# A change to a kernel

A Trainium2 kernel in raw Bass. Each change is traced through the code before it is run; then its result is given, and at the end why.

## The inputs

From the reference program:

~~~python
kernel_name = 'mk_xattn_seq_d2_seqx_r8_a694d0'
~~~

The reference program's inputs, by name, type and shape:

~~~text
x: float32 [16, 256, 128]
ctx_1024: float32 [16, 1601, 128]
mask_BxSxS_ik0: int32 [16, 256, 256]
mask_BxSxS2_if1: int32 [16, 256, 1601]
L0_xattn_sa_wq: float32 [128, 128]
L0_xattn_sa_bq: float32 [128]
L0_xattn_sa_wk: float32 [128, 128]
L0_xattn_sa_bk: float32 [128]
L0_xattn_sa_wv: float32 [128, 128]
L0_xattn_sa_bv: float32 [128]
L0_xattn_sa_wo: float32 [128, 128]
L0_xattn_sa_bo: float32 [128]
L0_xattn_ca_wq: float32 [128, 128]
L0_xattn_ca_bq: float32 [128]
L0_xattn_ca_wk: float32 [128, 128]
L0_xattn_ca_bk: float32 [128]
L0_xattn_ca_wv: float32 [128, 128]
L0_xattn_ca_bv: float32 [128]
L0_xattn_ca_wo: float32 [128, 128]
L0_xattn_ca_bo: float32 [128]
L0_xattn_ln1_g: float32 [128]
L0_xattn_ln1_b: float32 [128]
L0_xattn_ln2_g: float32 [128]
L0_xattn_ln2_b: float32 [128]
L0_xattn_ln3_g: float32 [128]
L0_xattn_ln3_b: float32 [128]
L0_xattn_router_w: float32 [128, 8]
L0_xattn_router_b: float32 [8]
L0_xattn_e_w1: float32 [8, 128, 512]
L0_xattn_e_b1: float32 [8, 512]
L0_xattn_e_w2: float32 [8, 512, 128]
L0_xattn_e_b2: float32 [8, 128]
L1_xattn_norm1_w: float32 [128]
L1_xattn_norm2_w: float32 [128]
L1_xattn_norm3_w: float32 [128]
L1_xattn_sa_wq: float32 [128, 128]
L1_xattn_sa_wk: float32 [128, 128]
L1_xattn_sa_wv: float32 [128, 128]
L1_xattn_sa_wo: float32 [128, 128]
L1_xattn_ca_wq: float32 [128, 128]
L1_xattn_ca_wk: float32 [128, 128]
L1_xattn_ca_wv: float32 [128, 128]
L1_xattn_ca_wo: float32 [128, 128]
L1_xattn_gate_w: float32 [8, 128]
L1_xattn_exp_w1: float32 [8, 512, 128]
L1_xattn_exp_w2: float32 [8, 128, 512]
L1_xattn_sh_w1: float32 [512, 128]
L1_xattn_sh_w2: float32 [128, 512]
~~~

## The kernel

This version passes the check below. Parts that the changes do not touch are left out, as marked.

~~~python
from contextlib import ExitStack
from dataclasses import dataclass, field
import numpy as np
import concourse.bass as bass
from concourse import mybir
F32 = mybir.dt.float32
F32R = mybir.dt.float32r
BF16 = mybir.dt.bfloat16
I32 = mybir.dt.int32
U32 = mybir.dt.uint32
ALU = mybir.AluOpType
ACT = mybir.ActivationFunctionType
AX = mybir.AxisListType.X
B, S, D, SK = 16, 256, 128, 1601
H, HD = 16, 8
P = 128
QT = S // P
HG = 4
NG = H // HG
GR = HG * HD
QROWS = 3 * GR
HP = 32
ROWS = 3 * HD
MROW = ROWS
VW = HD + 1
VCOLS = H * VW
VPAD = HP - VW
E0, E1, FF, TOPK = 8, 8, 512, 2
NF = FF // P
EPS = 1e-5
BIG = 2.0 ** 100
SCALE = float(1.0 / np.sqrt(np.float32(HD)))
KT = 13
KP = 7
BANK = 512
CHUNK = 404
LEAD = 2
CHUNKS = ((0, 399, 798, 1197), (0, 404, 793, 1197))
EXPERT_SLOTS = 2
LAST = 2 * B
def spans(n, step):
    return [(a, min(step, n - a)) for a in range(0, n, step)]
def wide(ap, n):
    return ap.unsqueeze(1).to_broadcast([ap.shape[0], n, ap.shape[1]])
# ... lines 45 to 59 left out
    n: int = 0
    ring: int = 0
    slot: int = 0
    prior: object = None
    beat: list = field(default_factory=list)
    led: bool = False
COST = {"SC": 0.2, "WV": 0.42, "MC": 0.1, "MS": 0.8, "SS": 0.35, "WS": 0.85, "QP": 1.75, "KC": 1.6, "VC": 1.4,
        "EF": 0.87, "ES": 1.8, "OT": 0.9, "OPT": 0.45, "OPM": 0.3, "XT": 0.45, "EBT": 0.3, "EBM": 0.3, "RT": 0.2,
        "NC": 0.45, "NS": 0.45, "SV": 0.5}
LATER = {"XT": 1.5, "RM1": 1.5, "LN1": 1.5, "RM2": 3.5, "LN2": 4.0, "OT": 2.0, "OPT": 1.5, "OPM": 1.0, "RT": 3.0,
         "R2": 3.0, "R3": 3.0, "EBT": 1.5, "EBM": 1.0, "NS": 1.5, "ML": 8.0}
D_RING = ("QP", "SV", "MS", "NS", "MC", "NC", "OT", "OPM", "KC", "VC", "RT", "EBM", "ES")
A_RING = ("XT", "SS", "WS", "SC", "OPT", "EBT", "EF")
def cost_of(item):
    if isinstance(item, list):
        return sum(cost_of(x) for x in item)
    return item.k0 if item.kind == "PAUSE" else COST.get(item.kind, 0.05)
def spaced(steps):
    return [(x, cost_of(x) + (0 if isinstance(x, list) else LATER.get(x.kind, 0))) for x in steps]
def weave(*lists):
    keyed = []
    for which, (begin, end, steps) in enumerate(lists):
        timed = spaced(steps)
        total, done = sum(cost for _, cost in timed), 0.0
        for x, cost in timed:
            keyed.append((begin + (end - begin) * (done + cost_of(x) / 2) / total, which, len(keyed), x))
            done += cost
    return [x for _, _, _, x in sorted(keyed, key=lambda k: k[:3])]
def flat(order):
    out = []
    for x in order:
        out += x if isinstance(x, list) else [x]
    return [x for x in out if x.kind != "PAUSE"]
def beat_of(steps):
    steps[0].beat = steps
    for x in steps[1:]:
        x.led = True
    return steps
def key_tiles(x):
    return [2 * x.i, 2 * x.i + 1] if not x.last else [2 * x.i]
class Plan:
    def __init__(self):
        self.at = {}
        self.waiting, self.ahead = [], []
    def make(self, kind, needs="", **more):
        step = Step(kind, **more)
        step.of = {name: self.at[name] for name in needs.split() if name in self.at}
        return step
    def put(self, name, *args, **more):
        step = self.make(*args, **more)
        self.at[name] = step
        return step
    def pause(self, us):
        return [Step("PAUSE", k0=us)]
    def loads(self, l, p, batch):
        return [self.put("x_in", "LX", "x_in_read", l=l, batch=batch), self.put("ctx", "CL", "ctx_read", batch=batch)]
    def self_masks(self, p, batch):
        out = []
        for i in range(2):
            out += self.mask(p, i, batch)
            self.at["mself"] = out[-1]
            if "ss" in self.at:
                out[-1].of["ss"] = self.at["ss"]
        return out
    def cross_masks(self, p, batch):
        out = []
        for i in range(2, 7):
            out += self.mask(p, i, batch)
            self.at["mcross", p] = out[-1]
        return out
    def mask(self, p, i, batch):
        load = self.put("words", "ML", p=p, i=i, batch=batch)
        if "mask" in self.at:
            load.of["mask"] = self.at["mask"]
        return [load, self.put("mask", "MK", "words", p=p, i=i)]
# ... lines 135 to 183 left out
    def keys(self, l, p):
        out = []
        for c, (k0, kn) in enumerate(spans(SK, 2 * BANK)):
            step = self.put("kl", "KC", "ctx", l=l, c=c, k0=k0, kn=kn, p=p)
            if c == 0:
                step.of.update({("moved", g): self.at.get(("moved", g)) for g in range(NG)})
            out.append(step)
        return out
    def values(self, l, p):
        out = []
        for i in (0, 6, 12):
            out.append(self.put(("vc", p), "VC", "ctx", l=l, i=i, last=i == 12, p=p))
        self.at["ctx_read"] = out[-1]
        return out
    def move_keys(self, g):
        return [self.put(("moved", g), "KD", "kl sc", g=g)]
# ... lines 200 to 214 left out
    def maximum_rows(self, l, p, g):
        return [self.put("nr", "NR", "mc", l=l, p=p, g=g, c=4 if l == 0 else 2),
                self.put(("nc", g), "NC", "nr", l=l, p=p, g=g)]
# ... lines 218 to 237 left out
    def attention(self, t):
        out = []
        for g in range(NG):
            for kp in range(KP):
                ahead = t * NG + g + (1 if kp < KP - LEAD else 2)
                if (kp - (KP - LEAD)) % KP == 0 and ahead < B * 2 * NG:
                    self.ahead = self.maxima(ahead // NG // B, ahead // NG % 2, ahead % NG)
                for pair in (0, 2):
                    sums, steps = self.scores(t // B, t % 2, g, kp, pair)
                    count = 2 if kp == 1 else 1
                    if ahead < B * 2 * NG:
                        steps += [self.ahead.pop(0) for _ in range(count)]
                    out.append(sums + beat_of(steps))
                if kp == KP - LEAD - 1 and ahead < B * 2 * NG:
                    rows = self.maximum_rows(ahead // NG // B, ahead // NG % 2, ahead % NG)
                    out.append(rows[0])
                elif kp == KP - LEAD and ahead - 1 < B * 2 * NG:
                    out.insert(len(out) - 1, rows[1])
            if t + 1 < LAST:
                out += self.move_keys(g)
        return out
    def first_maxima(self):
        out = self.maxima(0, 0, 0)
        out += self.maximum_rows(0, 0, 0)
        self.ahead = self.maxima(0, 0, 1)
        return out + [self.ahead.pop(0) for _ in range(2 * LEAD)]
    def last_sums(self):
        out = []
        while self.waiting:
            out += self.waiting.pop(0)
        return out
    def output(self, l, p):
        out = [self.put("otc", "OT", "wv", l=l, role="e", p=p), self.put("optc", "OPT", "otc", l=l, role="e", p=p),
               self.put("xe", "OPM", "optc", l=l, role="e", p=p)]
        out[-1].of["mid"] = self.at.get(("mid", p))
        out[-1].of["stored"] = self.at.get(("stored", p))
        return out
# ... lines 275 to 313 left out
    def hidden(self, l, p, e):
        out = []
        for half in range(2):
            step = self.put(("hidden", e), "EF", "xeT", l=l, p=p, i=e, c=half)
            step.of["load"] = self.at["load", 0, e]
            out.append(step)
        self.at["free", 0, e % EXPERT_SLOTS] = step
        return out
    def expert_out(self, l, p, e):
        step = self.make("ES", "xe comb", l=l, p=p, i=e)
        step.of["hidden"] = self.at["hidden", e]
        step.of["load"] = self.at["load", 1, e]
        self.at["xe"] = self.at["free", 1, e % EXPERT_SLOTS] = step
        return [step]
    def load_expert(self, l, e, part):
        step = self.put(("load", part, e), "EL", l=l, i=e, j=part)
        step.of["free"] = self.at.get(("free", part, e % EXPERT_SLOTS))
        return [step]
    def store(self, p, batch):
        return [self.put(("stored", p), "ST", "xe", p=p, batch=batch)]
def numbered(order):
    of_kind, rings = {}, {"d": [], "a": []}
    slots = {"d": 2, "a": 3}
    moved, loaded, groups, tanhs = {}, {}, 0, 0
    place = {id(x): i for i, x in enumerate(order)}
    for x in order:
        x.n = of_kind.get(x.kind, 0)
        of_kind[x.kind] = x.n + 1
        ring = "d" if x.kind in D_RING else "a" if x.kind in A_RING else None
        if ring:
            before, size = rings[ring], slots[ring]
            x.ring, x.slot = len(before), len(before) % size
            x.prior = before[-size] if len(before) >= size else None
            before.append(x)
        if x.kind == "KD":
            x.c = moved[x.g] = moved.get(x.g, 0) + 1
        elif x.kind == "EL":
            x.slot = x.i % EXPERT_SLOTS
            x.c = loaded.get((x.j, x.slot), 0)
            loaded[x.j, x.slot] = x.c + 1
        elif x.kind == "WV":
            x.c = groups
            groups += x.last
        elif x.kind == "EF" and x.l == 1:
            x.j, tanhs = tanhs, tanhs + 1
        x.of = {k: v for k, v in x.of.items() if v is not None and id(v) in place}
        assert all(place[id(v)] < place[id(x)] for v in x.of.values()), (x.kind, [v.kind for v in x.of.values()])
    return order
# ... lines 362 to 380 left out
        for g in range(NG):
            side += [(0.5, 0.52, plan.move_keys(g))]
        return flat(weave(*side, (0.75, 1.0, plan.first_maxima())))
    if t == LAST:
        return flat(plan.last_sums() + weave(*side))
    return flat(weave((0, 1, plan.attention(t)), *side))
NAMES = ("d_made", "d_read", "a_made", "a_read", "sums_made", "sums_read", "qx_split", "q_made", "maxima_made",
         "ln_step", "ln_var", "ln_root", "ln_scaled", "scaled", "rm_var", "rm_root", "rm_done", "rt_step", "rt_read", "rt_first",
         "rt_exp", "rt_second", "rt_gate", "rt_done", "bias_added", "silu_done", "key_high", "rows_inverted",
         "masks_made", "x_loaded", "ctx_loaded", "words_loaded")
MOVES = HG * 3
class Count:
    def __init__(self, sem):
        self.sem, self.n = sem, 0
    def mark(self, instruction):
        instruction.then_inc(self.sem, 1)
        self.n += 1
def nth(x):
    return x.n + 1
def in_ring(x):
    return x.ring + 1
def head_rows(j, n):
    return slice(HP * j, HP * j + n)
def probs_of(T, x):
    return T["probs_c"][(x.g * KP + x.i) % 2]
def wait_made(engine, M, x):
    if x.kind in D_RING:
        engine.wait_ge(M["d_read"], in_ring(x))
    elif x.kind in A_RING:
        engine.wait_ge(M["a_read"], in_ring(x))
    elif x.kind == "LX":
        engine.wait_ge(M["x_loaded"], 16 * nth(x))
    elif x.kind == "LN2":
        engine.wait_ge(M["ln_scaled"], nth(x))
    elif x.kind == "RM2":
        engine.wait_ge(M["rm_done"], nth(x))
    elif x.kind == "RS":
        engine.wait_ge(M["bias_added"], nth(x))
def wait_empty(pe, M, x):
    if x.prior:
        pe.wait_ge(M["d_read" if x.kind in D_RING else "a_read"], in_ring(x.prior))
        if x.prior.kind == "EF" and x.prior.l == 1:
            pe.wait_ge(M["silu_done"], x.prior.j + 1)
    return x.slot
def tensor_program(pe, T, M, order):
    for x in order:
        if x.led:
            continue
        if x.kind in D_RING:
            tile = T["d"][wait_empty(pe, M, x)]
        elif x.kind in A_RING:
            tile = T["a"][wait_empty(pe, M, x)]
        if x.kind == "XT":
            source = {"s": T["tmp_s"] if x.l else T["x_in"], "c": T["tmp_s"] if x.l else T["mid"][x.p],
                      "e": T["tmp_e"] if x.l else T["xe"][x.p]}[x.role]
            for made in x.of.values():
                wait_made(pe, M, made)
            for qt in range(QT):
                last = pe.transpose(tile[:, qt * P:(qt + 1) * P], source[:, qt, :], T["ident"][:])
            last.then_inc(M["a_made"], 1)
        elif x.kind == "QP":
            source = T["xT_c" if x.i == 2 else "xT_s"]
            pe.wait_ge(M["a_read"], in_ring(x.of["xc" if x.i == 2 else "xs"]))
            for g in range(NG):
                last = pe.matmul(tile[:, g * S:(g + 1) * S], T["w_pad"][:, x.l, x.i, g, :], source[:], start=True,
                                 stop=True)
            last.then_inc(M["d_made"], 1)
        elif x.kind == "SV":
            pe.wait_ge(M["a_read"], in_ring(x.of["xs"]))
            for kt in range(QT):
                last = pe.matmul(tile[:, kt * VCOLS:(kt + 1) * VCOLS], T["xT_s"][:, kt * P:(kt + 1) * P],
                                 T["w_val"][:, x.l, 0, :], start=True, stop=True)
            last.then_inc(M["d_made"], 1)
        elif x.kind in ("MS", "SS"):
            maxima = [y for y in x.beat if y.kind == "MS"]
            scores = [y for y in x.beat if y.kind == "SS"]
            for y in maxima:
                if y.g == 0 and y.j == 2:
                    pe.wait_ge(M["q_made"], nth(y.of["qs"]))
                    pe.wait_ge(M["q_made"], nth(y.of["ks"]))
                    if "mself" in y.of:
                        pe.wait_ge(M["masks_made"], nth(y.of["mself"]))
                mask = (T["mself_q"] if y.l else T["causal_q"])[:].rearrange("p a b -> p (a b)")
                for h in range(2):
                    pe.matmul(tile[:, h * BANK:(h + 1) * BANK], T["ident_b"][:], mask, start=True, stop=False)
            for y in scores:
                if y is not x:
                    wait_empty(pe, M, y)
                if y.j == 0:
                    pe.wait_ge(M["d_read"], in_ring(y.of["ns"]))
                mask = (T["mself_k"] if y.l else T["causal_k"])[:].rearrange("p a b -> p (a b)")
                pe.matmul(T["a"][y.slot][:], T["ident_b"][:], mask, start=True, stop=False)
# ... lines 473 to 487 left out
        elif x.kind in ("NS", "NC"):
# ... lines 489 to 507 left out
        elif x.kind in ("MC", "SC"):
# ... lines 509 to 523 left out
            for half in range(2):
                for y in scores:
# ... lines 526 to 531 left out
                                     start=not y.l, stop=not y.l or ends)
                    if ends:
                        last.then_inc(M["a_made"], 1)
                for y in maxima[half:half + 1]:
                    d = T["d"][wait_empty(pe, M, y) if y is not x else y.slot]
                    if "q" in y.of:
                        pe.wait_ge(M["q_made"], nth(y.of["q"]))
                    if "moved" in y.of:
                        pe.wait_ge(M["kc_moved", y.g], 16 * MOVES * y.of["moved"].c)
                    for h in range(2):
                        j, k0 = (y.j + h, y.k0) if y.l == 0 else (y.j, y.k0 + h * CHUNK)
                        rows = head_rows(j, ROWS)
                        last = pe.matmul(d[:, h * BANK:h * BANK + CHUNK],
                                         T["qc"][y.p][rows, y.g, y.i * P:(y.i + 1) * P],
                                         T["kc"][rows, y.g, k0:k0 + CHUNK], start=True, stop=True)
                    last.then_inc(M["d_made"], 1)
        elif x.kind == "WV":
            if x.j == 0:
                if "vc" in x.of:
                    pe.wait_ge(M["d_read"], in_ring(x.of["vc"]))
                if x.c >= 2:
                    pe.wait_ge(M["sums_read"], x.c - 1)
            if "sc" in x.of:
                pe.wait_ge(M["a_read"], in_ring(x.of["sc"]))
            acc = T["sums"][:, x.g % 2 * S:(x.g % 2 + 1) * S]
            half = x.j % 2 * S
# ... lines 558 to 591 left out
                last = pe.matmul(tile[:, k0:k0 + kn], T["w_key"][:, x.l, :], T["ctxT"][:, x.k0 + k0:x.k0 + k0 + kn],
                                 start=True, stop=True)
# ... lines 594 to 626 left out
        elif x.kind == "ES":
            load, hid = x.of["load"], T["hidden"][x.i % 2]
            pe.wait_ge(M["expert_loaded", 1, load.slot], 16 * (load.c + 1))
            if x.l == 0:
                pe.wait_ge(M["a_read"], in_ring(x.of["hidden"]))
            else:
                pe.wait_ge(M["silu_done"], x.of["hidden"].j + 1)
            for qt in range(QT):
                for f in range(NF):
                    last = pe.matmul(tile[:, qt * D:(qt + 1) * D], hid[:, f, qt * P:(qt + 1) * P],
                                     T["w_back"][load.slot][:, f * D:(f + 1) * D], start=f == 0, stop=f == NF - 1)
            last.then_inc(M["d_made"], 1)
def vector_program(dve, T, M, order):
    ln, rt = Count(M["ln_step"]), Count(M["rt_step"])
    for x in order:
        tile = T["d"][x.slot] if x.kind in D_RING else None
        rows = T["rows"]
        if x.kind in D_RING:
            dve.wait_ge(M["d_made"], in_ring(x))
        if x.kind == "QP":
            if x.n >= 1:
                dve.wait_ge(M["q_made"], x.n)
            dve.tensor_tensor(T["q_sum"][:], tile[:].rearrange("p (g s) -> p g s", g=NG),
                              T["b_pad"][:, x.l, x.i, :].unsqueeze(2).to_broadcast([P, NG, S]),
                              ALU.add).then_inc(M["d_read"], 1)
        elif x.kind == "SV":
            n = QT * VCOLS
            dve.tensor_tensor(T["vs"][:, 0:n].rearrange("p (k v) -> p k v", k=QT),
                              tile[:, 0:n].rearrange("p (k v) -> p k v", k=QT), wide(T["b_val"][:, x.l, 0, :], QT),
                              ALU.add).then_inc(M["d_read"], 1)
        elif x.kind == "MS":
            maxima = T["nm_s"][:].rearrange("p q (j r) -> p j q r", j=HG)
            dve.tensor_reduce(maxima[:, x.j:x.j + 2, :, MROW], tile[:].rearrange("p (h q k) -> p h q k", h=2, q=QT),
                              AX, ALU.max, negate=True).then_inc(M["d_read"], 1)
        elif x.kind in ("NS", "NC"):
            q = T["qs"] if x.kind == "NS" else T["qc"][x.p]
            dve.tensor_tensor(q[:, x.g, :], tile[:, 0:S], q[:, x.g, :].bitcast(F32), ALU.add).then_inc(M["d_read"], 1)
        elif x.kind == "MC":
            if x.l == 0:
                done = dve.tensor_reduce(T["chunk_max"][:, x.g % 2, x.i, x.j:x.j + 2, x.c],
                                         tile[:].rearrange("p (h n) -> p h n", h=2)[:, :, 0:CHUNK], AX, ALU.max)
            else:
                if "mask" in x.of:
                    dve.wait_ge(M["masks_made"], nth(x.of["mask"]))
                both = tile[:].rearrange("p (h n) -> p h n", h=2)[:, :, 0:CHUNK]
                mask = T["mcross_q"][x.p][:, x.i, x.k0:x.k0 + 2 * CHUNK].rearrange("p (h n) -> p h n", h=2)
# ... lines 673 to 677 left out
            dve.tensor_reduce(T["nm_c"][:].rearrange("p q (j r) -> p q j r", j=HG)[:, :, :, MROW],
                              T["chunk_max"][:, x.g % 2, :, :, 0:x.c], AX, ALU.max, negate=True).then_inc(M["maxima_made"], 1)
# ... lines 680 to 743 left out
        elif x.kind in ("RT", "R2", "R3"):
# ... lines 745 to 755 left out
                    dve.tensor_copy(lg[:], logits).then_inc(M["d_read"], 1)
# ... lines 757 to 797 left out
            dve.tensor_tensor(flat, tile[:, 0:QT * D], flat, ALU.add).then_inc(M["d_read"], 1)
# ... lines 799 to 813 left out
def scalar_program(act, T, M, order):
    for x in order:
        tile = T["a"][x.slot] if x.kind in A_RING else None
        if x.kind in A_RING:
# ... lines 818 to 840 left out
        elif x.kind == "EBT":
            act.activation(T["combT"][:], tile[0:E0, 0:S], ACT.Copy).then_inc(M["a_read"], 1)
        elif x.kind == "EF" and x.l == 0:
            for half in range(2):
                f = 2 * x.c + half
                done = act.activation(T["hidden"][x.i % 2][:, f, :], tile[:, half * S:(half + 1) * S], ACT.Gelu,
                                      bias=T["b_hid"][:, x.i, f:f + 1])
            done.then_inc(M["a_read"], 1)
        elif x.kind == "EF":
            act.activation(T["hidden"][x.i % 2][:, 2 * x.c:2 * x.c + 2, :].rearrange("p a b -> p (a b)"), tile[:],
                           ACT.Tanh, scale=0.5).then_inc(M["a_read"], 1)
def normalized(T, x):
    if x.l == 0:
        return T["mid"][x.p] if x.role == "s" else T["xe"][x.p]
    return T["x_in"] if x.i == 8 else T["mid"][x.p] if x.i == 9 else T["xe"][x.p]
def pool_program(pool, T, M, order):
    scaled = Count(M["scaled"])
    for x in order:
        if x.kind == "QP":
            dest = T["qs"] if x.i == 0 else T["ks"] if x.i == 1 else T["qc"][x.p]
            pool.wait_ge(M["d_read"], in_ring(x))
            pool.tensor_scalar(T["q_high"][:], T["q_sum"][:], T["low_rows"][:, int(x.i == 1):int(x.i == 1) + 1], 1.0,
                               ALU.mult, ALU.mult).then_inc(M["qx_split"], 1)
            pool.wait_ge(M["qx_split"], nth(x))
            pool.tensor_tensor(dest[:], T["q_sum"][:], T["q_high"][:].bitcast(F32),
                               ALU.subtract).then_inc(M["q_made"], 1)
        elif x.kind == "RS":
            value, row = (T["x_in"], 0) if x.role == "s" else (T["mid"][x.p], 1)
            turned = x.of["xs" if x.role == "s" else "xc"]
            for made in x.of.values():
                if made is not turned:
                    wait_made(pool, M, made)
            pool.wait_ge(M["a_made"], in_ring(turned))
            pool.tensor_tensor(value[:], value[:], wide(T["rows"][:, row, :], QT),
                               ALU.add).then_inc(M["bias_added"], 1)
        elif x.kind == "LN1":
            pool.wait_ge(M["ln_var"], nth(x))
            pool.tensor_tensor(T["rstd_" + x.role][:], T["mean_var_" + x.role][:, :, 1], T["halves"][:],
                               ALU.pow).then_inc(M["ln_root"], 1)
        elif x.kind == "LN2":
            value = normalized(T, x)
            mean_var, rstd = T["mean_var_" + x.role], T["rstd_" + x.role]
            pool.wait_ge(M["ln_root"], nth(x))
            for qt in range(QT):
                scaled.mark(pool.tensor_scalar(value[:, qt, :], value[:, qt, :], mean_var[:, qt, 0:1],
                                               rstd[:, qt:qt + 1], ALU.subtract, ALU.mult))
            pool.wait_ge(scaled.sem, scaled.n)
            scaled.mark(pool.tensor_tensor(value[:], value[:], wide(T["rows"][:, x.i, :], QT), ALU.mult))
            pool.wait_ge(scaled.sem, scaled.n)
            pool.tensor_tensor(value[:], value[:], wide(T["rows"][:, x.i + 1, :], QT),
                               ALU.add).then_inc(M["ln_scaled"], 1)
        elif x.kind == "RM1":
            pool.wait_ge(M["rm_var"], QT * nth(x))
            pool.tensor_tensor(T["rstd_" + x.role][:], T["mean_var_" + x.role][:, :, 1], T["halves"][:],
                               ALU.pow).then_inc(M["rm_root"], 1)
        elif x.kind == "RM2":
            value, tmp, rstd = normalized(T, x), T["tmp_" + x.role], T["rstd_" + x.role]
            pool.wait_ge(M["rm_root"], nth(x))
            for qt in range(QT):
                scaled.mark(pool.tensor_scalar(tmp[:, qt, :], value[:, qt, :], rstd[:, qt:qt + 1], 1.0, ALU.mult,
                                               ALU.mult))
            pool.wait_ge(scaled.sem, scaled.n)
            pool.tensor_tensor(tmp[:], tmp[:], wide(T["rows"][:, x.i, :], QT), ALU.mult).then_inc(M["rm_done"], 1)
def sync_program(sp, T, M, order, t, out):
    for x in order:
        if x.kind == "LX":
            source = out if x.l else t["x"]
            if "x_in_read" in x.of:
                sp.wait_ge(M["d_read"], in_ring(x.of["x_in_read"]))
            sp.dma_start(T["x_in"][:], source[bass.ds(x.batch, 1)].rearrange("a (q p) d -> (a p) q d", p=P)
                         ).then_inc(M["x_loaded"], 16)
        elif x.kind == "CL":
            if "ctx_read" in x.of:
                sp.wait_ge(M["d_made"], in_ring(x.of["ctx_read"]))
            sp.dma_start(T["ctxT"][:], t["ctxT"][bass.ds(x.batch, 1)].rearrange("a p n -> (a p) n")
                         ).then_inc(M["ctx_loaded"], 16)
        elif x.kind == "KD":
            sp.wait_ge(M["d_read"], in_ring(x.of["kl"]))
            if "sc" in x.of:
                sp.wait_ge(M["a_made"], in_ring(x.of["sc"]))
            for j in range(HG):
                head = x.g * GR + j * HD
                for part, source in enumerate((T["k_hi"], T["k_lo"], T["k_hi"])):
# ... lines 924 to 926 left out
        elif x.kind == "ML":
# ... lines 928 to 930 left out
            if "mask" in x.of:
                sp.wait_ge(M["masks_made"], nth(x.of["mask"]))
            sp.dma_start(view, mask_source(t, x.i, bass.ds(x.batch, 1))).then_inc(M["words_loaded"], 16)
        elif x.kind == "EL":
            if "free" in x.of:
                sp.wait_ge(M["d_made" if x.j else "a_made"], in_ring(x.of["free"]))
            sp.dma_start(T["w_back" if x.j else "w_in"][x.slot][:],
                         t["experts"][x.l * E0 + x.i, :, x.j * FF:(x.j + 1) * FF]
                         ).then_inc(M["expert_loaded", x.j, x.slot], 16)
        elif x.kind == "ST":
            wait_made(sp, M, x.of["xe"])
            sp.dma_start(out[bass.ds(x.batch, 1)].rearrange("a (q p) d -> (a p) q d", p=P), T["xe"][x.p][:]
                         ).then_inc(M["stored"], 16)
    for g in range(NG):
        moved = [x for x in order if x.kind == "KD" and x.g == g]
        if moved:
            sp.wait_ge(M["kc_moved", g], 16 * MOVES * len(moved))
    for kind, name in (("LX", "x_loaded"), ("CL", "ctx_loaded"), ("ML", "words_loaded"), ("ST", "stored")):
        count = sum(x.kind == kind for x in order)
        if count:
            sp.wait_ge(M[name], 16 * count)
MASK_FULL = SK // P
def mask_tile(T, x):
    if x.i < 2:
        return (T["mself_q"], T["mself_k"])[x.i][:]
    if x.i < 4:
        return T["mcross_q"][x.p][:, x.i - 2:x.i - 1, :]
    if x.i < 6:
        return T["mcross_k"][x.p][:, (x.i - 4) * 6:(x.i - 3) * 6, :]
    return T["mcross_k"][x.p][0:SK - MASK_FULL * P, MASK_FULL:MASK_FULL + 1, :]
def mask_source(t, i, b):
    if i < 2:
        return t[("mself", "mselfT")[i]][b].rearrange("a (q p) k -> (a p) q k", p=P)
    if i < 4:
        return t["mcross"][b, (i - 2) * P:(i - 1) * P, :].rearrange("a p k -> p a k")
    if i < 6:
        return t["mcrossT"][b, (i - 4) * 6 * P:(i - 3) * 6 * P, :].rearrange("a (q p) k -> (a p) q k", p=P)
    return t["mcrossT"][b, MASK_FULL * P:SK, :].rearrange("a p k -> p a k")
def build(nc, t, out):
    with ExitStack() as ctx:
        program(ctx, nc, t, out)
def program(ctx, nc, t, out):
    pe, dve, act, pool, sp = nc.tensor, nc.vector, nc.scalar, nc.gpsimd, nc.sync
    def sb(name, shape, dtype=F32):
        return ctx.enter_context(nc.sbuf_tensor(name, shape, dtype))
    def psum(name, shape):
        return ctx.enter_context(nc.psum_tensor(name, shape, F32))
    def pair(name, shape, dtype=F32):
        return [sb(f"{name}{n}", shape, dtype) for n in range(2)]
    T = {
        "ident": sb("ident", [P, P]), "ident_b": sb("ident_b", [P, P], BF16), "iota": sb("iota", [P, E0]),
        "causal_q": sb("causal_q", [P, QT, S], BF16), "causal_k": sb("causal_k", [P, QT, S], BF16),
        "w_pad": sb("w_pad", [P, 2, 3, NG, P]), "b_pad": sb("b_pad", [P, 2, 3, NG]),
        "low_rows": sb("low_rows", [P, 2]), "w_key": sb("w_key", [P, 2, D]), "w_val": sb("w_val", [P, 2, 2, VCOLS]),
        "w_out": sb("w_out", [P, 2, 2, D]), "b_k": sb("b_k", [P, 2]), "b_val": sb("b_val", [P, 2, 2, VCOLS]),
        "rows": sb("rows", [P, 11, D]), "router": sb("router", [P, 2, E0]), "router_b": sb("router_b", [P, E0]),
        "b_hid": sb("b_hid", [P, E0, NF]), "b_eo": sb("b_eo", [E0, D]), "halves": sb("halves", [P, 2]),
        "ctxT": sb("ctxT", [P, SK]), "k_hi": sb("k_hi", [P, SK], F32R), "k_lo": sb("k_lo", [P, SK], F32R),
        "mask_words": sb("mask_words", [P, SK], I32), "kc": sb("kc", [P, NG, SK], F32R),
        "vc": pair("vc", [P, KT * VCOLS + VPAD]), "vs": sb("vs", [P, QT * VCOLS + VPAD]),
        "qs": sb("qs", [P, NG, S], F32R), "ks": sb("ks", [P, NG, S], F32R), "qc": pair("qc", [P, NG, S], F32R),
        "q_sum": sb("q_sum", [P, NG, S]), "q_high": sb("q_high", [P, NG, S], F32R),
        "mself_q": sb("mself_q", [P, QT, S], BF16), "mself_k": sb("mself_k", [P, QT, S], BF16),
        "mcross_q": pair("mcross_q", [P, QT, SK], BF16), "mcross_k": pair("mcross_k", [P, KT, S], BF16),
        "probs_c": pair("probs_c", [P, HG, BANK]), "probs_s": sb("probs_s", [P, HG, BANK]),
        "hidden": pair("hidden", [P, NF, S]), "w_in": pair("w_in", [P, FF]),
        "w_back": pair("w_back", [P, NF * D]),
        "o_s": sb("o_s", [P, NG, S]), "o_c": sb("o_c", [P, NG, S]),
        "nm_s": sb("nm_s", [P, QT, P]), "nm_c": sb("nm_c", [P, QT, P]), "chunk_max": sb("chunk_max", [P, 2, QT, HG, 4]),
# ... lines 1000 to 1008 left out
    for role in "se":
        T["stats_" + role] = sb("stats_" + role, [P, QT, 6])
        T["mean_var_" + role] = sb("mean_var_" + role, [P, QT, 2])
        T["rstd_" + role] = sb("rstd_" + role, [P, QT])
        T["rden_" + role] = sb("rden_" + role, [P, QT, H])
    M = {name: ctx.enter_context(nc.semaphore(name)) for name in NAMES + ("stored",)}
    for g in range(NG):
        M["kc_moved", g] = ctx.enter_context(nc.semaphore(f"kc_moved{g}"))
    for n in range(EXPERT_SLOTS):
        for part in range(2):
            M["expert_loaded", part, n] = ctx.enter_context(nc.semaphore(f"expert_loaded{part}{n}"))
    set_up, cleared, placed = (ctx.enter_context(nc.semaphore(n)) for n in ("set_up", "cleared", "placed"))
    loads = ("ident", "iota", "w_key", "w_val", "w_out", "b_k", "b_val", "rows", "router", "router_b", "b_hid", "b_eo",
             "halves")
    w_split = [values[:, 0:3 * NG * QROWS].rearrange("p (n g r) -> p n g r", n=3, g=NG) for values in T["vc"]]
    for name in loads:
        sp.dma_start(T[name][:], t[name]).then_inc(set_up, 16)
    for n, name in enumerate(("causal_q", "causal_k")):
        sp.dma_start(T["probs_c"][n][:, 0:QT, 0:S], t[name]).then_inc(set_up, 16)
    for l in range(2):
        sp.dma_start(w_split[l], t["w_split"][:, l]).then_inc(set_up, 16)
    for tile in (T["b_pad"], T["low_rows"], T["w_pad"], T["nm_s"], T["nm_c"]):
        dve.memset(tile[:], 0.0)
    dve.memset(T["vs"][:], 0.0)
    for values in T["vc"]:
        dve.memset(values[:, (KT - 1) * VCOLS:], 0.0)
    dve.memset(T["q_sum"][:], 1.0)
    dve.memset(T["k_hi"][:].bitcast(F32), 1.0).then_inc(cleared, 1)
    dve.wait_ge(cleared, 1)
    dve.wait_ge(set_up, 16 * (len(loads) + 4))
    dve.tensor_copy(T["causal_q"][:], T["probs_c"][0][:, 0:QT, 0:S])
    dve.tensor_copy(T["causal_k"][:], T["probs_c"][1][:, 0:QT, 0:S])
    dve.tensor_copy(T["ident_b"][:], T["ident"][:])
    for part in range(3):
        for l, n in ((0, 0), (0, 1), (0, 2), (1, 0), (1, 1), (1, 2)):
            split = w_split[l][:, n, :, part * GR:(part + 1) * GR]
            padded = T["w_pad"][:, l, n].rearrange("p g (j r) -> p g j r", j=HG)[:, :, :, part * HD:(part + 1) * HD]
            copied = dve.tensor_copy(padded, split.rearrange("p g (j r) -> p g j r", j=HG))
    copied.then_inc(cleared, 1)
    sp.wait_ge(cleared, 1)
    moves = 0
    for j in range(HG):
        for part in range(3):
            rows = slice(HP * j + part * HD, HP * j + (part + 1) * HD)
            sp.dma_start(T["b_pad"][rows], t["b_q"][part * GR + j * HD:part * GR + (j + 1) * HD]).then_inc(placed, 16)
        for which, part in ((0, 2), (1, 1)):
            rows = slice(HP * j + part * HD, HP * j + (part + 1) * HD)
            sp.dma_start(T["low_rows"][rows, which:which + 1], T["q_sum"][0:HD, 0, 0:1]).then_inc(placed, 16)
        moves += 5
    for l in range(2):
        sp.dma_start(T["b_pad"][MROW:P:HP, l, 1, :], T["q_sum"][0:HG, 0, 0:NG]).then_inc(placed, 16)
        moves += 1
    sp.wait_ge(cleared, 2)
    for g in range(NG):
        sp.dma_start(T["kc"][MROW:P:HP, g, :].bitcast(F32), T["k_hi"][0:HG, :].bitcast(F32)).then_inc(placed, 16)
        moves += 1
    sp.wait_ge(placed, 16 * moves)
    def restart():
        nc.all_engine_barrier()
        for n, sem in enumerate(M.values()):
            (sp, pool, act, dve)[n % 4].sem_clear(sem)
        nc.all_engine_barrier()
    def run(order):
        tensor_program(pe, T, M, order)
        vector_program(dve, T, M, order)
        scalar_program(act, T, M, order)
        pool_program(pool, T, M, order)
        sync_program(sp, T, M, order, t, out)
    plan = Plan()
    def rounds(first, last):
        order = []
        for now in range(first, last + 1):
            order += round_of(plan, now)
        run(numbered(order))
# ... lines 1083 to 1086 left out
def kernel(**inputs):
# ... lines 1088 to 1091 left out
    def layer(n):
        return lambda name: a[f"L{n}_xattn_{name}"]
    l0, l1 = layer(0), layer(1)
    zero = np.zeros(D, f32)
    def values(w):
        padded = np.zeros((D, H, VW), f32)
        padded[:, :, :HD] = w.reshape(D, H, HD)
        return padded.reshape(D, VCOLS)
    def value_bias(b):
        padded = np.ones((H, VW), f32)
        padded[:, :HD] = b.reshape(H, HD)
        return np.broadcast_to(padded.reshape(1, VCOLS), (P, VCOLS))
    def thrice(w):
        return np.repeat(w.reshape(D, NG, 1, GR), 3, axis=2).reshape(D, NG, QROWS)
    def row_bias(b):
        return np.tile(b.reshape(NG, GR).T, (3, 1))
    tri = np.tril(np.ones((S, S), bool))
    causal = np.where(tri, f32(0), f32(-BIG)).astype(f32)
    def tiles(m):
        return m.reshape(QT, P, S).transpose(1, 0, 2)
    def expert(w1, w2):
        return np.concatenate([w1, w2.reshape(NF, P, D).transpose(1, 0, 2).reshape(P, NF * D)], axis=1)
    w1s = [l0("e_w1")[e] for e in range(E0)] + [l1("exp_w1")[e].T for e in range(E1)] + [l1("sh_w1").T]
    w2s = [l0("e_w2")[e] for e in range(E0)] + [l1("exp_w2")[e].T for e in range(E1)] + [l1("sh_w2").T]
    arrays = {
# ... lines 1117 to 1123 left out
        "head_sel": np.tile(np.kron(np.eye(HG, dtype=f32), np.ones((HD, 1), f32)), (3, 1)),
# ... lines 1125 to 1153 left out
    t = {k: nc.dram_tensor(f"in_{k}", v.shape, mybir.dt.from_np(v.dtype), kind="ExternalInput").ap()
         for k, v in arrays.items()}
    out = nc.dram_tensor("out_x", (B, S, D), F32, kind="ExternalOutput").ap()
# ... lines 1157 to 1160 left out
~~~

## The check

Each version is built for the chip and then run in the instruction-level simulator with its race detector on. The run must end, and the outputs must be finite and agree with the reference within bounds. A version can fail by a data race, a semaphore race, a deadlock, NaN or inf, wrong values, a read of memory that it has not written, or a refusal by the build. The simulator fills memory that was never written with NaN and refuses most reads of bytes that still belong to an earlier tile. The race detector takes semaphore waits and drains, with what follows from them, as order. Queue order serves between TensorE's matmuls and transposes, except in the row-tile case below; on another engine it does not order a compute instruction's write after an earlier compute instruction's read, whatever the distance. It also counts as data races, when nothing orders them, two engines on one PSUM bank and 32-partition quadrant, reads included; two matmuls from different row tiles of one tiling mode into one bank and quadrant; and two Pool instructions in which different Q7 cores both read or both write the same 16 partitions, the cores being counted from each operand's start partition. A wait on an engine's compute instruction covers its earlier compute instructions. Most reads of SBUF or PSUM bytes last written under another tensor's name are refused, padding included.

## Change 1, to the kernel above

~~~diff
--- before.py
+++ after.py
@@ -63,10 +63,10 @@
     prior: object = None
     beat: list = field(default_factory=list)
     led: bool = False
-COST = {"SC": 0.2, "WV": 0.42, "MC": 0.1, "MS": 0.8, "SS": 0.35, "WS": 0.85, "QP": 1.75, "KC": 1.6, "VC": 1.4,
+COST = {"SC": 0.2, "WV": 0.42, "MC": 0.1, "MS": 0.8, "SS": 0.35, "WS": 0.85, "QP": 0.45, "KC": 1.6, "VC": 1.4,
         "EF": 0.87, "ES": 1.8, "OT": 0.9, "OPT": 0.45, "OPM": 0.3, "XT": 0.45, "EBT": 0.3, "EBM": 0.3, "RT": 0.2,
         "NC": 0.45, "NS": 0.45, "SV": 0.5}
-LATER = {"XT": 1.5, "RM1": 1.5, "LN1": 1.5, "RM2": 3.5, "LN2": 4.0, "OT": 2.0, "OPT": 1.5, "OPM": 1.0, "RT": 3.0,
+LATER = {"QP": 3.0, "XT": 1.5, "RM1": 1.5, "LN1": 1.5, "RM2": 3.5, "LN2": 4.0, "OT": 2.0, "OPT": 1.5, "OPM": 1.0, "RT": 3.0,
          "R2": 3.0, "R3": 3.0, "EBT": 1.5, "EBM": 1.0, "NS": 1.5, "ML": 8.0}
 D_RING = ("QP", "SV", "MS", "NS", "MC", "NC", "OT", "OPM", "KC", "VC", "RT", "EBM", "ES")
 A_RING = ("XT", "SS", "WS", "SC", "OPT", "EBT", "EF")
@@ -334,7 +334,7 @@
 def numbered(order):
     of_kind, rings = {}, {"d": [], "a": []}
     slots = {"d": 2, "a": 3}
-    moved, loaded, groups, tanhs = {}, {}, 0, 0
+    moved, loaded, made, query, groups, tanhs = {}, {}, {}, None, 0, 0
     place = {id(x): i for i, x in enumerate(order)}
     for x in order:
         x.n = of_kind.get(x.kind, 0)
@@ -347,6 +347,9 @@
             before.append(x)
         if x.kind == "KD":
             x.c = moved[x.g] = moved.get(x.g, 0) + 1
+        elif x.kind == "QP":
+            x.c = made[x.i] = made.get(x.i, 0) + 1
+            x.of["prior"], query = query, x
         elif x.kind == "EL":
             x.slot = x.i % EXPERT_SLOTS
             x.c = loaded.get((x.j, x.slot), 0)
@@ -384,11 +387,12 @@
     if t == LAST:
         return flat(plan.last_sums() + weave(*side))
     return flat(weave((0, 1, plan.attention(t)), *side))
-NAMES = ("d_made", "d_read", "a_made", "a_read", "sums_made", "sums_read", "qx_split", "q_made", "maxima_made",
+NAMES = ("d_made", "d_read", "a_made", "a_read", "sums_made", "sums_read", "q_high", "maxima_made",
          "ln_step", "ln_var", "ln_root", "ln_scaled", "scaled", "rm_var", "rm_root", "rm_done", "rt_step", "rt_read", "rt_first",
          "rt_exp", "rt_second", "rt_gate", "rt_done", "bias_added", "silu_done", "key_high", "rows_inverted",
          "masks_made", "x_loaded", "ctx_loaded", "words_loaded")
 MOVES = HG * 3
+QMOVES = (NG * HG * 3 + 1, NG * HG * 3, NG * HG * 3 + 1)
 class Count:
     def __init__(self, sem):
         self.sem, self.n = sem, 0
@@ -441,10 +445,8 @@
         elif x.kind == "QP":
             source = T["xT_c" if x.i == 2 else "xT_s"]
             pe.wait_ge(M["a_read"], in_ring(x.of["xc" if x.i == 2 else "xs"]))
-            for g in range(NG):
-                last = pe.matmul(tile[:, g * S:(g + 1) * S], T["w_pad"][:, x.l, x.i, g, :], source[:], start=True,
-                                 stop=True)
-            last.then_inc(M["d_made"], 1)
+            pe.matmul(tile[:, 0:S], T["w_query"][:, x.l, x.i, :], source[:], start=True,
+                      stop=True).then_inc(M["d_made"], 1)
         elif x.kind == "SV":
             pe.wait_ge(M["a_read"], in_ring(x.of["xs"]))
             for kt in range(QT):
@@ -456,8 +458,8 @@
             scores = [y for y in x.beat if y.kind == "SS"]
             for y in maxima:
                 if y.g == 0 and y.j == 2:
-                    pe.wait_ge(M["q_made"], nth(y.of["qs"]))
-                    pe.wait_ge(M["q_made"], nth(y.of["ks"]))
+                    pe.wait_ge(M["q_moved", 0], 16 * QMOVES[0] * y.of["qs"].c)
+                    pe.wait_ge(M["q_moved", 1], 16 * QMOVES[1] * y.of["ks"].c)
                     if "mself" in y.of:
                         pe.wait_ge(M["masks_made"], nth(y.of["mself"]))
                 mask = (T["mself_q"] if y.l else T["causal_q"])[:].rearrange("p a b -> p (a b)")
@@ -535,7 +537,7 @@
                 for y in maxima[half:half + 1]:
                     d = T["d"][wait_empty(pe, M, y) if y is not x else y.slot]
                     if "q" in y.of:
-                        pe.wait_ge(M["q_made"], nth(y.of["q"]))
+                        pe.wait_ge(M["q_moved", 2], 16 * QMOVES[2] * y.of["q"].c)
                     if "moved" in y.of:
                         pe.wait_ge(M["kc_moved", y.g], 16 * MOVES * y.of["moved"].c)
                     for h in range(2):
@@ -644,11 +646,13 @@
         if x.kind in D_RING:
             dve.wait_ge(M["d_made"], in_ring(x))
         if x.kind == "QP":
-            if x.n >= 1:
-                dve.wait_ge(M["q_made"], x.n)
-            dve.tensor_tensor(T["q_sum"][:], tile[:].rearrange("p (g s) -> p g s", g=NG),
-                              T["b_pad"][:, x.l, x.i, :].unsqueeze(2).to_broadcast([P, NG, S]),
-                              ALU.add).then_inc(M["d_read"], 1)
+            bias = T["b_query"][:, x.l, x.i:x.i + 1]
+            if "prior" in x.of:
+                dve.wait_ge(M["q_moved", x.of["prior"].i], 16 * QMOVES[x.of["prior"].i] * x.of["prior"].c)
+            dve.tensor_scalar(T["q_hi"][:], tile[:, 0:S], bias, None, ALU.add).then_inc(M["q_high"], 1)
+            dve.wait_ge(M["q_high"], nth(x))
+            dve.scalar_tensor_tensor(out=T["q_lo"][:], in0=tile[:, 0:S], scalar=bias, in1=T["q_hi"][:].bitcast(F32),
+                                     op0=ALU.add, op1=ALU.subtract).then_inc(M["d_read"], 1)
         elif x.kind == "SV":
             n = QT * VCOLS
             dve.tensor_tensor(T["vs"][:, 0:n].rearrange("p (k v) -> p k v", k=QT),
@@ -856,15 +860,7 @@
 def pool_program(pool, T, M, order):
     scaled = Count(M["scaled"])
     for x in order:
-        if x.kind == "QP":
-            dest = T["qs"] if x.i == 0 else T["ks"] if x.i == 1 else T["qc"][x.p]
-            pool.wait_ge(M["d_read"], in_ring(x))
-            pool.tensor_scalar(T["q_high"][:], T["q_sum"][:], T["low_rows"][:, int(x.i == 1):int(x.i == 1) + 1], 1.0,
-                               ALU.mult, ALU.mult).then_inc(M["qx_split"], 1)
-            pool.wait_ge(M["qx_split"], nth(x))
-            pool.tensor_tensor(dest[:], T["q_sum"][:], T["q_high"][:].bitcast(F32),
-                               ALU.subtract).then_inc(M["q_made"], 1)
-        elif x.kind == "RS":
+        if x.kind == "RS":
             value, row = (T["x_in"], 0) if x.role == "s" else (T["mid"][x.p], 1)
             turned = x.of["xs" if x.role == "s" else "xc"]
             for made in x.of.values():
@@ -914,6 +910,19 @@
                 sp.wait_ge(M["d_made"], in_ring(x.of["ctx_read"]))
             sp.dma_start(T["ctxT"][:], t["ctxT"][bass.ds(x.batch, 1)].rearrange("a p n -> (a p) n")
                          ).then_inc(M["ctx_loaded"], 16)
+        elif x.kind == "QP":
+            sp.wait_ge(M["d_read"], in_ring(x))
+            dest = T["qs"] if x.i == 0 else T["ks"] if x.i == 1 else T["qc"][x.p]
+            for j in range(HG):
+                for part, source in enumerate((T["q_hi"], T["q_lo"] if x.i == 1 else T["q_hi"],
+                                               T["q_hi"] if x.i == 1 else T["q_lo"])):
+                    for g in range(NG):
+                        head = g * GR + j * HD
+                        rows = slice(HP * j + part * HD, HP * j + (part + 1) * HD)
+                        sp.dma_start(dest[rows, g, :].bitcast(F32), source[head:head + HD, :].bitcast(F32)
+                                     ).then_inc(M["q_moved", x.i], 16)
+            if x.i != 1:
+                sp.dma_start(dest[MROW:P:HP, :, :].bitcast(F32), T["none"][0:HG, :, :]).then_inc(M["q_moved", x.i], 16)
         elif x.kind == "KD":
             sp.wait_ge(M["d_read"], in_ring(x.of["kl"]))
             if "sc" in x.of:
@@ -941,6 +950,9 @@
             wait_made(sp, M, x.of["xe"])
             sp.dma_start(out[bass.ds(x.batch, 1)].rearrange("a (q p) d -> (a p) q d", p=P), T["xe"][x.p][:]
                          ).then_inc(M["stored"], 16)
+    for i in range(3):
+        moved = [x for x in order if x.kind == "QP" and x.i == i]
+        sp.wait_ge(M["q_moved", i], 16 * QMOVES[i] * len(moved))
     for g in range(NG):
         moved = [x for x in order if x.kind == "KD" and x.g == g]
         if moved:
@@ -980,8 +992,8 @@
     T = {
         "ident": sb("ident", [P, P]), "ident_b": sb("ident_b", [P, P], BF16), "iota": sb("iota", [P, E0]),
         "causal_q": sb("causal_q", [P, QT, S], BF16), "causal_k": sb("causal_k", [P, QT, S], BF16),
-        "w_pad": sb("w_pad", [P, 2, 3, NG, P]), "b_pad": sb("b_pad", [P, 2, 3, NG]),
-        "low_rows": sb("low_rows", [P, 2]), "w_key": sb("w_key", [P, 2, D]), "w_val": sb("w_val", [P, 2, 2, VCOLS]),
+        "w_query": sb("w_query", [P, 2, 3, D]), "b_query": sb("b_query", [P, 2, 3]),
+        "w_key": sb("w_key", [P, 2, D]), "w_val": sb("w_val", [P, 2, 2, VCOLS]),
         "w_out": sb("w_out", [P, 2, 2, D]), "b_k": sb("b_k", [P, 2]), "b_val": sb("b_val", [P, 2, 2, VCOLS]),
         "rows": sb("rows", [P, 11, D]), "router": sb("router", [P, 2, E0]), "router_b": sb("router_b", [P, E0]),
         "b_hid": sb("b_hid", [P, E0, NF]), "b_eo": sb("b_eo", [E0, D]), "halves": sb("halves", [P, 2]),
@@ -989,7 +1001,7 @@
         "mask_words": sb("mask_words", [P, SK], I32), "kc": sb("kc", [P, NG, SK], F32R),
         "vc": pair("vc", [P, KT * VCOLS + VPAD]), "vs": sb("vs", [P, QT * VCOLS + VPAD]),
         "qs": sb("qs", [P, NG, S], F32R), "ks": sb("ks", [P, NG, S], F32R), "qc": pair("qc", [P, NG, S], F32R),
-        "q_sum": sb("q_sum", [P, NG, S]), "q_high": sb("q_high", [P, NG, S], F32R),
+        "q_hi": sb("q_hi", [P, S], F32R), "q_lo": sb("q_lo", [P, S], F32R), "none": sb("none", [HG, NG, S]),
         "mself_q": sb("mself_q", [P, QT, S], BF16), "mself_k": sb("mself_k", [P, QT, S], BF16),
         "mcross_q": pair("mcross_q", [P, QT, SK], BF16), "mcross_k": pair("mcross_k", [P, KT, S], BF16),
         "probs_c": pair("probs_c", [P, HG, BANK]), "probs_s": sb("probs_s", [P, HG, BANK]),
@@ -1012,6 +1024,8 @@
         T["rstd_" + role] = sb("rstd_" + role, [P, QT])
         T["rden_" + role] = sb("rden_" + role, [P, QT, H])
     M = {name: ctx.enter_context(nc.semaphore(name)) for name in NAMES + ("stored",)}
+    for i in range(3):
+        M["q_moved", i] = ctx.enter_context(nc.semaphore(f"q_moved{i}"))
     for g in range(NG):
         M["kc_moved", g] = ctx.enter_context(nc.semaphore(f"kc_moved{g}"))
     for n in range(EXPERT_SLOTS):
@@ -1027,37 +1041,26 @@
         sp.dma_start(T["probs_c"][n][:, 0:QT, 0:S], t[name]).then_inc(set_up, 16)
     for l in range(2):
         sp.dma_start(w_split[l], t["w_split"][:, l]).then_inc(set_up, 16)
-    for tile in (T["b_pad"], T["low_rows"], T["w_pad"], T["nm_s"], T["nm_c"]):
+    for tile in (T["none"], T["nm_s"], T["nm_c"]):
         dve.memset(tile[:], 0.0)
     dve.memset(T["vs"][:], 0.0)
     for values in T["vc"]:
         dve.memset(values[:, (KT - 1) * VCOLS:], 0.0)
-    dve.memset(T["q_sum"][:], 1.0)
     dve.memset(T["k_hi"][:].bitcast(F32), 1.0).then_inc(cleared, 1)
     dve.wait_ge(cleared, 1)
     dve.wait_ge(set_up, 16 * (len(loads) + 4))
     dve.tensor_copy(T["causal_q"][:], T["probs_c"][0][:, 0:QT, 0:S])
     dve.tensor_copy(T["causal_k"][:], T["probs_c"][1][:, 0:QT, 0:S])
     dve.tensor_copy(T["ident_b"][:], T["ident"][:])
-    for part in range(3):
-        for l, n in ((0, 0), (0, 1), (0, 2), (1, 0), (1, 1), (1, 2)):
-            split = w_split[l][:, n, :, part * GR:(part + 1) * GR]
-            padded = T["w_pad"][:, l, n].rearrange("p g (j r) -> p g j r", j=HG)[:, :, :, part * HD:(part + 1) * HD]
-            copied = dve.tensor_copy(padded, split.rearrange("p g (j r) -> p g j r", j=HG))
+    for l, n in ((0, 0), (0, 1), (0, 2), (1, 0), (1, 1), (1, 2)):
+        copied = dve.tensor_copy(T["w_query"][:, l, n].rearrange("p (g r) -> p g r", g=NG), w_split[l][:, n, :, 0:GR])
     copied.then_inc(cleared, 1)
     sp.wait_ge(cleared, 1)
     moves = 0
-    for j in range(HG):
-        for part in range(3):
-            rows = slice(HP * j + part * HD, HP * j + (part + 1) * HD)
-            sp.dma_start(T["b_pad"][rows], t["b_q"][part * GR + j * HD:part * GR + (j + 1) * HD]).then_inc(placed, 16)
-        for which, part in ((0, 2), (1, 1)):
-            rows = slice(HP * j + part * HD, HP * j + (part + 1) * HD)
-            sp.dma_start(T["low_rows"][rows, which:which + 1], T["q_sum"][0:HD, 0, 0:1]).then_inc(placed, 16)
-        moves += 5
-    for l in range(2):
-        sp.dma_start(T["b_pad"][MROW:P:HP, l, 1, :], T["q_sum"][0:HG, 0, 0:NG]).then_inc(placed, 16)
-        moves += 1
+    for g in range(NG):
+        sp.dma_start(T["b_query"][g * GR:(g + 1) * GR], t["b_q"][0:GR, :, :, g]).then_inc(placed, 16)
+        sp.dma_start(T["ks"][MROW:P:HP, g, :].bitcast(F32), T["k_hi"][0:HG, 0:S].bitcast(F32)).then_inc(placed, 16)
+        moves += 2
     sp.wait_ge(cleared, 2)
     for g in range(NG):
         sp.dma_start(T["kc"][MROW:P:HP, g, :].bitcast(F32), T["k_hi"][0:HG, :].bitcast(F32)).then_inc(placed, 16)
~~~

### Trace

1. Hunks in order.
 - `COST`/`LATER`: QP gets cheaper with a 3.0 lag, which only moves weave positions.
 - `numbered`: QP gains `x.c` (count per `i`) and `of["prior"]` (the previous QP).
 - `NAMES`: `qx_split` and `q_made` go, `q_high` comes; `QMOVES` = (49, 48, 49).
 - Tensor QP: one matmul into `tile[:, 0:S]` instead of four.
 - MS and MC waits move to `q_moved`.
 - Vector QP: writes `q_hi`, then `q_lo`, [128, 256] each.
 - Pool QP: removed.
 - Sync QP: 48 DMAs of 8 partitions into `qs`, `ks` or `qc`, plus one for row 24 when `i != 1`.
 - Sync tail: three final waits.
 - Tensors: `w_pad`, `b_pad`, `low_rows`, `q_sum`, `q_high` go; `w_query`, `b_query`, `q_hi`, `q_lo`, `none` come.
 - Setup: memsets, copies and placing DMAs are rewritten.

2. Counts. For each `i`, HG·3·NG = 4·3·4 = 48 DMAs, plus one for `i` = 0 and 2, gives 49, 48, 49, matching `QMOVES`. The first `qs` ends at 784, the second at 1568. Can a later QP's increments fill an earlier wait? SP issues a QP's DMAs only after `sp.wait_ge(M["d_read"], in_ring(x))`, and the vector engine reaches that increment only after `dve.wait_ge(M["q_moved", x.of["prior"].i], ...)` for the previous QP. Only one QP's moves are in flight at a time, so each full count is unambiguous.

3. `prior` bookkeeping. For the first QP `query` is None, and the filter `if v is not None and id(v) in place` drops it, so the vector engine skips the wait. The next QPs wait for the preceding one of any `i`, which protects `q_hi` and `q_lo` from being overwritten while DMAs read them. `x.c` is set when the QP is met, before its users are executed. At the end of a run SP waits for every move, so a restart leaves none in flight. No gap here.

4. Vector QP operands. `tensor_scalar` reads PSUM and a [P, 1] SBUF scalar; `scalar_tensor_tensor` reads one PSUM tensor and one SBUF tensor. The Trainium skill's PSUM page allows at most one PSUM tensor input, which holds. The read of `q_hi` by the second instruction is preceded by `dve.wait_ge(M["q_high"], nth(x))`, with one increment per QP. The ring slot is released by `d_read` on the second instruction, and that also covers the first one's read.

5. Write after read on the destinations. Removed waits: pool on `d_read`, pool on `qx_split`, vector and tensor engine on `q_made`. Could the DMAs overwrite `qs` while earlier score matmuls read it? The chain is QP matmul -> `d_made` -> vector `d_read` -> SP, and a wait on an engine's compute instruction covers its earlier compute instructions, so matmuls and NS additions earlier in program order are done. The new writes inherit that order.

6. Readers of the moved rows. MS at `g == 0 and j == 2` waits for both `q_moved` 0 and 1; MC waits for `q_moved` 2 where `"q" in y.of`. NS and NC follow through tensor-engine results. The part of `maxima` that sets `q` is left out, and is not guessed at.

7. Deadlock. SP's QP waits for a QP earlier or equal in the common order, and the vector wait on `prior` refers to a QP whose SP moves stand earlier. The tensor beat hoists only MS, SS, MC and SC steps. No printed line closes a cycle.

8. Setup. `w_query` copies columns `0:GR` of the thrice-repeated weights, that is part 0 for all four groups, filling 4·32 = 128 columns. The `vc` tail memset starts at 12·144 = 1728, beyond the 1152 columns of `w_split`. `placed` counts: two per group plus one per group for `kc`, agreeing with `moves`. `ks` row 24 gets 1.0 from `k_hi`, whose memset increments `cleared` to 1 before SP passes. `none` is zeroed before that as well. `b_query` takes a strided `t["b_q"][0:GR, :, :, g]`, one element per run; the skill calls that slow, not illegal. Space shrinks by more than 10 KiB per partition.

9. Coverage of the destinations. The old pool line wrote `dest[:]`, all 128 partitions. The new moves write `rows = slice(HP * j + part * HD, HP * j + (part + 1) * HD)`. For j=0: 0:8, 8:16, 16:24. For j=1: 32:40, 40:48, 48:56. For j=3: 96:104, 104:112, 112:120. The row-24 DMA adds `MROW:P:HP` = 24, 56, 88, 120. Partitions 25–31, 57–63, 89–95 and 121–127 of `qs` and of both `qc` tiles get nothing.

10. Does setup fill those partitions? The memset tuple is now `(T["none"], T["nm_s"], T["nm_c"])`, followed by `vs`, the `vc` tails and `k_hi`. The placing DMAs touch `b_query`, `ks` row 24 and `kc` row 24. None names `qs` or `qc`. The setup is printed in full between the semaphores and `restart`.

11. Does anything read them? Score matmuls slice rows, for example `head_rows(j, ROWS)`, which covers 24 rows of a head. But the vector NS/NC branch runs `dve.tensor_tensor(q[:, x.g, :], tile[:, 0:S], q[:, x.g, :].bitcast(F32), ALU.add)`, with `q` either `qs` or `qc`. Its input spans all 128 partitions. On the first NS or NC for g=0, partitions 25–31 of that operand have never been written by anything; the old `dest[:]` write had supplied zeros there. The read cannot be avoided by any schedule.

12. Consequence. Those bytes hold the simulator's NaN fill. The printed MC slice excludes them, so finite final values would be conceivable, but the read itself is of unwritten memory and comes at the first NS or NC.

13. Weighing. Semaphore counts, WAR order, operand legality and setup hold on the printed lines. The certain fault is the full-partition read in NS/NC of rows the narrower DMAs leave unwritten. The forecast is a refusal as a read of never-written memory, with NaN on the way as the nearest alternative label.

Verdict before the run: it reads memory that it has not written, or goes out of bounds (chance of passing: 4 in 100).

### Result

The version was refused by the build.

~~~text
ValueError: Your last dimension for in_b_q ap.ap=[[4, 192]] isn't contiguous! This results in O(n) DMAs for 1 element each. Fix or silence with `dma_start(..., allow_slow_non_contiguous=True)` or `with nc.allow_non_contiguous_dma(reason=...)`, which add [1, 1] padding
  line 1160, in kernel: build(nc, t, out)
  line 983, in build: program(ctx, nc, t, out)
  line 1061, in program: sp.dma_start(T["b_query"][g * GR:(g + 1) * GR], t["b_q"][0:GR, :, :, g]).then_inc(placed, 16)
~~~

## Trying a fix

The build refuses the source `t["b_q"][0:GR, :, :, g]`. The last axis holds the four groups, so fixing `g` leaves elements four apart: GR = 32 rows times 2 layers times 3 projections is 192 elements, the message's `[[4, 192]]`. The change introduced this load; the old `b_pad` load kept the group axis whole. The repair must read contiguous rows and select the group on chip. A small staging tile takes all of `b_q[0:GR]` for each group, and four vector copies fill `b_query`. Separately, steps 9 to 12 of the trace show rows 25-31 of each quadrant unwritten in `qs` and `qc`, read by NS/NC; this build never got there. Zeroing the destinations in setup restores what the old `dest[:]` write supplied; `ks` is included.

~~~diff
--- before.py
+++ after.py
@@ -994,4 +994,5 @@
         "causal_q": sb("causal_q", [P, QT, S], BF16), "causal_k": sb("causal_k", [P, QT, S], BF16),
         "w_query": sb("w_query", [P, 2, 3, D]), "b_query": sb("b_query", [P, 2, 3]),
+        "b_groups": sb("b_groups", [P, 2, 3, NG]),
         "w_key": sb("w_key", [P, 2, D]), "w_val": sb("w_val", [P, 2, 2, VCOLS]),
         "w_out": sb("w_out", [P, 2, 2, D]), "b_k": sb("b_k", [P, 2]), "b_val": sb("b_val", [P, 2, 2, VCOLS]),
@@ -1042,6 +1043,10 @@
     for l in range(2):
         sp.dma_start(w_split[l], t["w_split"][:, l]).then_inc(set_up, 16)
+    for g in range(NG):
+        sp.dma_start(T["b_groups"][g * GR:(g + 1) * GR], t["b_q"][0:GR]).then_inc(set_up, 16)
     for tile in (T["none"], T["nm_s"], T["nm_c"]):
         dve.memset(tile[:], 0.0)
+    for tile in (T["qs"], T["ks"], *T["qc"]):
+        dve.memset(tile[:].bitcast(F32), 0.0)
     dve.memset(T["vs"][:], 0.0)
     for values in T["vc"]:
@@ -1049,8 +1054,11 @@
     dve.memset(T["k_hi"][:].bitcast(F32), 1.0).then_inc(cleared, 1)
     dve.wait_ge(cleared, 1)
-    dve.wait_ge(set_up, 16 * (len(loads) + 4))
+    dve.wait_ge(set_up, 16 * (len(loads) + 4 + NG))
     dve.tensor_copy(T["causal_q"][:], T["probs_c"][0][:, 0:QT, 0:S])
     dve.tensor_copy(T["causal_k"][:], T["probs_c"][1][:, 0:QT, 0:S])
     dve.tensor_copy(T["ident_b"][:], T["ident"][:])
+    for g in range(NG):
+        rows = slice(g * GR, (g + 1) * GR)
+        dve.tensor_copy(T["b_query"][rows], T["b_groups"][rows, :, :, g])
     for l, n in ((0, 0), (0, 1), (0, 2), (1, 0), (1, 1), (1, 2)):
         copied = dve.tensor_copy(T["w_query"][:, l, n].rearrange("p (g r) -> p g r", g=NG), w_split[l][:, n, :, 0:GR])
@@ -1059,7 +1067,6 @@
     moves = 0
     for g in range(NG):
-        sp.dma_start(T["b_query"][g * GR:(g + 1) * GR], t["b_q"][0:GR, :, :, g]).then_inc(placed, 16)
         sp.dma_start(T["ks"][MROW:P:HP, g, :].bitcast(F32), T["k_hi"][0:HG, 0:S].bitcast(F32)).then_inc(placed, 16)
-        moves += 2
+        moves += 1
     sp.wait_ge(cleared, 2)
     for g in range(NG):
~~~

Every `b_q` read is now a contiguous block, and the vector wait grows by exactly NG loads. `placed` counts one DMA fewer per group. The zeroing precedes the first `cleared` increment, which SP waits for before writing `ks` row 24. The staging tile costs 96 bytes per partition, well inside the space the change freed. The remaining risk is a deadlock or race in the woven QP moves, which this build never reached, or a dependence in left-out lines. Chance of passing: 72 in 100.

The patched version passed the check.

The pass confirms that the contiguous load with an on-chip choice of group cures the refusal; the patched version was not run on a chip. A contiguous read was not the only way past the refusal, as "must" in the try has it: the message also offers `allow_slow_non_contiguous=True` and `nc.allow_non_contiguous_dma`, neither of which was run. The moves by DMA stay, and the price of the new load is one staging tile and four copies. Its four setup loads take the place of the four refused ones. The zeroing of `qs`, `ks` and both `qc` was in the same run, so the pass does not show that it was needed.

## Why change 1 failed

The rule that decides is the builder's: in this raw Bass kernel, a DMA operand's last dimension must not be strided unless slow access is explicitly allowed. It comes from the message; the Trainium skill's DMA page says that a strided last dimension lowers to one descriptor per element and should be rearranged. Before the change, each load of `b_q` took its rows with all trailing dimensions, which protected it.

On a chip. The build refuses this version, so no program exists and nothing reaches a chip.

The trace in hindsight. Step 8 met the deciding line and let it go: "one element per run; the skill calls that slow, not illegal". It took a slow pattern for an accepted one and did not ask whether the builder itself checks it. The skill's advice to rearrange such a DMA marked the spot, though it is advice and not a refusal.

Steps 9 to 12 followed the rows of `qs` and `qc` that no printed line fills to the full-partition NS/NC read. No run showed that fault: the build stopped the first version, and the patched version already zeroes those tiles. Step 13 ranked it first after step 8 had cleared the build, and its statement that setup holds on the printed lines was false, since the refused DMA is a setup line. Step 8's `placed` count was right.

To carry over. When a change adds a DMA, work out the step of each operand's last dimension after indexing and slicing; fixing the last index of a tensor is one way to make it larger than 1. Such an operand can be refused by the builder unless slow access is explicitly allowed. Settle such build checks before ranking faults that need a run.
